# A change to a kernel

A Trainium2 kernel in raw Bass. Each change is traced through the code before it is run; then its result is given, and at the end why.

## The inputs

From the reference program:

~~~python
kernel_name = 'mk_perceiver_d1_seqx_r4_5a2f39'
~~~

The reference program's inputs, by name, type and shape:

~~~text
x: float32 [2, 256, 512]
ctx_2048: float32 [2, 4096, 512]
itok_BxS_0_1023: int32 [2, 256]
L0_xattn_W_kvc: float32 [512, 128]
L0_xattn_W_dq: float32 [512, 192]
L0_xattn_W_uq: float32 [192, 2048]
L0_xattn_W_qr: float32 [192, 1024]
L0_xattn_W_uk: float32 [128, 2048]
L0_xattn_W_kr: float32 [128, 64]
L0_xattn_W_uv: float32 [128, 2048]
L0_xattn_W_o: float32 [2048, 512]
L0_attn_Wq: float32 [512, 1024]
L0_attn_Wk: float32 [512, 512]
L0_attn_Wv: float32 [512, 512]
L0_attn_Wo: float32 [1024, 512]
L0_ffn_w_gate: float32 [1408, 512]
L0_ffn_w_up: float32 [1408, 512]
L0_ffn_w_down: float32 [512, 1408]
L0_ffn_up_reorder_index: int32 [512]
L0_ffn_down_reorder_index: int32 [1408]
~~~

## The kernel

This version passes the check below. Parts that the changes do not touch are left out, as marked.

~~~python
from contextlib import ExitStack
import numpy as np
import concourse.bass as bass
from concourse import mybir
F32 = mybir.dt.float32
BF16 = mybir.dt.bfloat16
I32 = mybir.dt.int32
U32 = mybir.dt.uint32
ALU = mybir.AluOpType
ACT = mybir.ActivationFunctionType
AX = mybir.AxisListType
P = 128
B, S, D = 2, 256, 512
LK = 4096
NT = B * S // P
TPB = S // P
DC = D // P
H, HD, KVC, QC, R = 16, 128, 128, 192, 64
QLO, QHI = P, QC - P
LOOKBACK = 8
WIN = LOOKBACK + 1
GQ = P // H
NG = P // GQ
GK = WIN * GQ
GN = 96
XSCALE = 1.0 / float(np.sqrt(np.float32(HD + R)))
NEG = -1e30
MB = 4
NH, NKV, AD = 16, 8, 64
REP = NH // NKV
SOFTCAP = 50.0
ASCALE = 256.0 ** -0.5
VW = 66
FI = 1408
NB = FI // P
FCH = [(0, 3), (3, 3), (6, 3), (9, 2)]
NCH = len(FCH)
FW = 3 * P
NPC = NB + D // P
THALF = [(0, 6), (6, 5)]
ROUND = 1.5 * 2.0 ** 14
FP8_MAX = 448.0
EPS = 1e-5
HG = 4
NP = H // 2
NHG = H // HG
PW = 3 * P
SMALL = 19264
QSTEPS = [[0, 0, 0, 0, 1, 1, 0, 0, 0, 0, 0]] + [[1, 1, 1, 0, 1, 1, 1, 1, 1, 1, 6]] * 2 + [[1, 1, 1, 0, 1, 1, 1, 1, 1, 0, 6]]
class Slot:
    def __init__(self, t, free, done, read):
        self.t, self.free, self.done, self.read = t, free, done, read
class Banks:
    def __init__(self, tensors, done, read):
        self.tensors, self.done, self.read = tensors, done, read
        self.n, self.n_done, self.n_read = 0, [0] * len(tensors), [0] * len(tensors)
        self.slots = {}
    def take(self, key):
        assert key not in self.slots, key
        i = self.n % len(self.tensors)
        self.n += 1
        free = (self.read[i], self.n_read[i])
        self.n_done[i] += 1
        self.n_read[i] += 1
        s = Slot(self.tensors[i], free, (self.done[i], self.n_done[i]), (self.read[i], self.n_read[i]))
        self.slots[key] = s
        return s
class Own:
    def __init__(self, sem):
        self.sem, self.n = sem, 0
    def inc(self, ins):
        self.n += 1
        ins.then_inc(self.sem, 1)
def on_act(kind, i):
    return i % 2 == 0
def units(i):
    return 4 if i % TPB else 2
def unit_no(i, u):
    return i // TPB * 6 + i % TPB * 2 + u
def qsteps(ti, place):
    first = sum(map(sum, QSTEPS[:ti])) + sum(QSTEPS[ti][:place])
    return range(first, first + QSTEPS[ti][place])
def qtops(ti, place):
    return [(j + 2) // 3 for j in qsteps(ti, place) if (j == 0 or j % 3 == 1) and (j + 2) // 3 < NPC]
def turned(ti, point):
    def out(t, place):
        return [j // 3 - 1 for j in qsteps(t, place) if j and j % 3 == 0]
    if point == 0:
        return out(ti - 1, 9)[1:] + out(ti - 1, 10)[1:] if ti else []
    if point == 5:
        return (out(ti, 9) + out(ti, 10))[:1]
    return [p for place in {1: (0, 1), 2: (2, 3), 3: (4, 5), 4: (6, 7, 8)}[point] for p in out(ti, place)]
def halves(p):
    return [(0, 2 * DC)] if p < NB else THALF
def chunk(i):
    return FCH[i][0] * P, FCH[i][1] * P
class Arena:
    def __init__(self, nc, at):
        self.nc, self.at = nc, at
    def put(self, name, shape, dt=F32):
        size = int(np.prod(shape[1:])) * (2 if dt == BF16 else 4)
        t = self.nc.alloc_sbuf_tensor_at(name, shape, dt, offset=self.at)
        self.at += (size + 31) // 32 * 32
        return t
def build(nc, a, out):
    with ExitStack() as es:
        T, A, V, G, SP = nc.tensor, nc.scalar, nc.vector, nc.gpsimd, nc.sync
        def sem(name):
            return es.enter_context(nc.semaphore(name))
        banks = Banks([es.enter_context(nc.psum_tensor(f"ps{i}", [P, 512], F32)) for i in range(7)],
                      [sem(f"s_ps_done{i}") for i in range(7)], [sem(f"s_ps_read{i}") for i in range(7)])
        obank = Banks([es.enter_context(nc.psum_tensor("psO", [P, 512], F32))], [sem("s_po_done")], [sem("s_po_read")])
        at, ot_at = banks.slots, obank.slots
        m = Arena(nc, (nc.sbuf_base + 31) // 32 * 32)
        ident, identb = m.put("ident", [P, P]), m.put("identb", [P, P], BF16)
        x1, tab = m.put("x1", [P, NT * D]), m.put("tab", [P, NT * P])
        half, st, st_s = m.put("half", [P, 1]), m.put("st", [P, 12]), m.put("st_s", [P, 12])
        hN, hT = m.put("hN", [P, D]), m.put("hT", [P, D])
        segi = m.put("segi", [P, NT], I32)
        seg, beg, upos, bstart, qrow = (m.put(n, [P, NT]) for n in ("seg", "beg", "upos", "bstart", "qrow"))
# ... lines 121 to 135 left out
        gq, uq_hi = m.put("gq", [P, NP * PW]), m.put("uq_hi", [P, NP * P])
# ... lines 137 to 141 left out
        pat, mtmp = m.put("pat", [P, 2 * GK]), m.put("mtmp", [P, 2 * GK])
        msk = m.put("msk", [P, MB * GN], BF16)
# ... lines 144 to 209 left out
        qrows = nc.dram_tensor("q_rows", (NB, P, 2 * D), BF16).ap()
        qdown = nc.dram_tensor("q_down", (DC, P, FI), BF16).ap()
        scales = nc.dram_tensor("q_scales", (2 * NB + D // P, P), F32).ap()
        ld = {n: sem("s_ld_" + n) for n in (
            "ident", "segi", "bstart", "pat", "wdq", "x1", "tab", "wkvc", "wkr", "wqr", "wq", "wk", "wv", "wao", "tri", "cg", "kt9", "qrow", "qtab", "di",
            "qwg", "qwu", "qwd", "wsg", "wsu", "wsd")}
        ld_w = [{n: sem(f"s_ld_{n}{g}") for n in ("uq_lo", "uq_hi", "uk", "uv", "wo")} for g in range(NHG)]
        ld_wr, ld_wd = [sem(f"s_ld_wr{i}") for i in range(3)], [sem(f"s_ld_wd{i}") for i in range(3)]
        put_wb, put_sc = [sem(f"s_put_wb{i}") for i in range(3)], sem("s_put_sc")
        stored = sem("s_stored")
        s_var, s_rstd, s_hN = sem("s_var"), sem("s_rstd"), sem("s_hN")
        s_var_s, s_rstd_s, s_hN_s = sem("s_var_s"), sem("s_rstd_s"), sem("s_hN_s")
        s_var_f, s_rstd_f, s_xscale = sem("s_var_f"), sem("s_rstd_f"), sem("s_xscale")
        s_idx, s_eg, s_zero, s_msk = sem("s_idx"), sem("s_eg"), sem("s_zero"), sem("s_msk")
        s_wqs, s_wkj, s_exp, s_rec, s_prob = (sem(n) for n in ("s_wqs", "s_wkj", "s_exp", "s_rec", "s_prob"))
        s_identb, s_v1, s_srot, s_sn = sem("s_identb"), sem("s_v1"), sem("s_srot"), sem("s_sn")
        s_px, s_tri = sem("s_px"), sem("s_tri")
        s_wtop, s_wmag, s_wadd, s_wout, s_wsc = (sem(n) for n in ("s_wtop", "s_wmag", "s_wadd", "s_wout", "s_wsc"))
        s_xtop, s_xmag, s_xq = sem("s_xtop"), sem("s_xmag"), sem("s_xq")
        s_silu, s_gated = sem("s_silu"), sem("s_gated")
        s_ttop, s_tmag, s_tq, s_ot = sem("s_ttop"), sem("s_tmag"), sem("s_tq"), sem("s_ot")
        dve, act = Own(sem("s_dve_own")), Own(sem("s_act_own"))
        def take(key, ring=banks):
            ps = ring.take(key)
            if ps.free[1]:
                T.wait_ge(*ps.free)
            return ps
        def by_hq(buf, h0, n, step=1):
            return buf[:].rearrange("p (q h) -> p h q", h=H)[:, h0:h0 + (n - 1) * step + 1:step, :]
        def gq_lo(h):
            return gq[:, h // 2 * PW + h % 2 * P:h // 2 * PW + (h % 2 + 1) * P]
        def wq_lo(h):
            return wqr_lo[:, h * P:(h + 1) * P]
        def wq_hi(h):
            return wqr_hi[h % 2 * QHI:(h % 2 + 1) * QHI, h // 2 * P:(h // 2 + 1) * P]
        def gq_hi(h):
            return gq[h % 2 * QHI:(h % 2 + 1) * QHI, h // 2 * PW + 2 * P:(h // 2 + 1) * PW]
        def matmuls(parts):
            for o, terms in parts:
                for n, (l, rh) in enumerate(terms):
                    ins = T.matmul(o, l, rh, start=n == 0, stop=n == len(terms) - 1)
            return ins
        def pe_query_transposes(j):
            g = 2 * j // HG
            ps = take(("uq", j))
            for i, k in enumerate(("uq_lo", "uq_lo", "uq_hi")):
                if 2 * j % HG == 0 and i != 1:
                    T.wait_ge(ld_w[g][k], 16 if k == "uq_lo" else 32)
                src = uq_lo[:, (2 * j + i) * HD:(2 * j + i + 1) * HD] if i < 2 else uq_hi[:, j * P:(j + 1) * P]
                ins = T.transpose(ps.t[:, i * P:(i + 1) * P], src, ident[:])
            ins.then_inc(ps.done[0], 1)
            ps = take(("uk", j))
            if 2 * j % HG == 0:
                T.wait_ge(ld_w[g]["uk"], 16)
            for i in range(2):
                ins = T.transpose(ps.t[:, i * P:(i + 1) * P], uk[:, (2 * j + i) * HD:(2 * j + i + 1) * HD], ident[:])
            ins.then_inc(ps.done[0], 1)
        def pe_query_fold(j):
            t = tw[j % 2]
            ps = take(("g", j))
            T.wait_ge(*at["uq", j].read)
            T.wait_ge(*at["uk", j].read)
            for i in range(2):
                T.matmul(ps.t[:, i * P:(i + 1) * P], t[:, i * P:(i + 1) * P], t[:, PW + i * P:PW + (i + 1) * P], start=True, stop=True)
            for i in range(2):
                ins = T.matmul(ps.t[i * QHI:(i + 1) * QHI, 2 * P:PW], t[:, 2 * P + i * QHI:2 * P + (i + 1) * QHI],
                               t[:, PW + i * P:PW + (i + 1) * P], start=True, stop=True, tile_position=(0, i * QHI))
            ins.then_inc(ps.done[0], 1)
        def pe_value_transposes(g):
            ps = take(("uv", g))
            T.wait_ge(ld_w[g]["uv"], 16)
            for i in range(HG):
                h = g * HG + i
                ins = T.transpose(ps.t[:, i * P:(i + 1) * P], uv[:, h * HD:(h + 1) * HD], ident[:])
            ins.then_inc(ps.done[0], 1)
        def pe_output_fold(g):
            T.wait_ge(*at["uv", g].read)
            T.wait_ge(ld_w[g]["wo"], 16)
            for i in range(HG):
                ps = take(("vo", g * HG + i))
                T.matmul(ps.t[:], uvT[g % 2][:, i * HD:(i + 1) * HD], wo[g][:, i * D:(i + 1) * D],
                         start=True, stop=True).then_inc(ps.done[0], 1)
        def pe_h_transpose(key, made, no):
            ps = take(key)
            T.wait_ge(made, no + 1)
            for k in range(DC):
                ins = T.transpose(ps.t[:, k * P:(k + 1) * P], hN[:, k * P:(k + 1) * P], ident[:])
            ins.then_inc(ps.done[0], 1)
        def pe_window_transposes(ti, s):
            for jj in range(3):
                ps = take(("wt", ti, 3 * s + jj))
                for k in range(DC):
                    o = (3 * s + jj) * D + k * P
                    ins = T.transpose(ps.t[:, k * P:(k + 1) * P], cg[:, o:o + P], ident[:])
                ins.then_inc(ps.done[0], 1)
        def pe_key_latents(ti, s):
            ps = take(("kl", ti, s))
            for jj in range(3):
                T.wait_ge(*at["wt", ti, 3 * s + jj].read)
            cb = ct[(3 * ti + s) % 2]
            matmuls([(ps.t[:, 0:3 * P], [(wkvc[:, k * KVC:(k + 1) * KVC], cb[:, k * 3 * P:(k + 1) * 3 * P])
                                         for k in range(DC)])]).then_inc(ps.done[0], 1)
        def pe_output_projection(ti, turn):
            po = take(("xo", ti), obank)
            if ti == 0:
                T.wait_ge(*at["vo", H - 2].read)
                T.wait_ge(*at["vo", H - 1].read)
            for n in range(4):
                T.wait_ge(*at["oc", ti, n].read)
            ov = oc[:].rearrange("p (q h) -> p h q", h=H)
            for h in range(H):
                if turn and h == H // 2:
                    pe_turn(turned(ti + 1, 4))
                ins = T.matmul(po.t[:], ov[:, h, :], vo[:, h * D:(h + 1) * D], start=h == 0, stop=h == H - 1)
            ins.then_inc(po.done[0], 1)
            if turn:
                pe_turn(turned(ti + 1, 5))
        def pe_turn(pieces):
            for p in pieces:
                T.wait_ge(s_wout, p + 1)
                T.wait_ge(s_identb, 1)
                for n, (o, blocks) in enumerate(halves(p)):
                    ps = take(("wq", p, n))
                    pb = ps.t[:].bitcast(BF16)
                    for j in range(blocks):
                        ins = T.transpose(pb[:, j * P:(j + 1) * P], wm[p % 3][:, (o + j) * P:(o + j + 1) * P], identb[:])
                    ins.then_inc(ps.done[0], 1)
        def pe_cross(ti):
# ... lines 338 to 401 left out
            for s in range(3):
                T.wait_ge(*at["kr", ti, s].read)
            T.wait_ge(s_msk, ti + 1)
            if ti == 0:
                T.wait_ge(s_eg, 1)
                T.wait_ge(s_zero, 2)
            for n in range(4):
                ps = take(("sc", ti, n))
                matmuls([(ps.t[:, i * GN:(i + 1) * GN],
                          [(eg[:, g % (NG // MB) * P:(g % (NG // MB) + 1) * P], msk[:, g // (NG // MB) * GN:(g // (NG // MB) + 1) * GN]),
                           (qa[:, g * P:(g + 1) * P], kc[:, g * GK:g * GK + GN]),
                           (qr[:, g * P:(g + 1) * P], kr[:, g * GK:g * GK + GN])])
                         for i, g in enumerate(range(4 * n, 4 * n + 4))]).then_inc(ps.done[0], 1)
            if ti == NT - 1:
                pe_h_transpose(("shT", 0), s_hN_s, 0)
            if ti:
                pe_output_projection(ti - 1, True)
            else:
                pe_turn(turned(0, 4) + turned(0, 5))
            for n in range(4):
                T.wait_ge(*at["kn", ti, n].read)
            pe_weights_transposed(ti, 0)
            for n in range(4):
                if n < 3:
                    pe_weights_transposed(ti, n + 1)
                ps = take(("oc", ti, n))
                T.wait_ge(*at["pT", ti, n].read)
                q = pt[n % 2]
                matmuls([(ps.t[:, i * P:(i + 1) * P], [(kn[:, (4 * n + i) * P:(4 * n + i + 1) * P],
                                                        q[:, i * P:(i + 1) * P])]) for i in range(4)]).then_inc(ps.done[0], 1)
        def pe_weights_transposed(ti, n):
            ps = take(("pT", ti, n))
            T.wait_ge(s_prob, 4 * ti + n + 1)
            for i in range(4):
                ins = T.transpose(ps.t[0:GK, i * P:(i + 1) * P], pr[n][:, i * GK:(i + 1) * GK], ident[:])
            ins.then_inc(ps.done[0], 1)
        def pe_project_queries(i, n):
            ps = take(("sq", i, n))
            if i == 0 and n == 0:
                T.wait_ge(ld["wq"], 16)
            matmuls([(ps.t[:], [(hT[:, k * P:(k + 1) * P], wq[:, k * 1024 + n * 512:k * 1024 + (n + 1) * 512])
                                for k in range(DC)])]).then_inc(ps.done[0], 1)
        def pe_project_keys(i):
            ps = take(("sk", i))
            T.wait_ge(*at["shT", i].read)
            if i == 0:
                T.wait_ge(ld["wk"], 16)
            matmuls([(ps.t[:], [(hT[:, k * P:(k + 1) * P], wk[:, k * 512:(k + 1) * 512]) for k in range(DC)])]).then_inc(ps.done[0], 1)
        def pe_project_values(i):
            ps = take(("sv", i))
            if i == 0:
                T.wait_ge(ld["wv"], 16)
            matmuls([(ps.t[:], [(hT[:, k * P:(k + 1) * P], wv[:, k * 512:(k + 1) * 512]) for k in range(DC)])]).then_inc(ps.done[0], 1)
# ... lines 455 to 467 left out
        def unit_blocks(i, u):
            if i % TPB:
                return [(kh, kt) for kh in (2 * u, 2 * u + 1) for kt in (i - 1, i)]
            return [(kh, i) for kh in range(4 * u, 4 * u + 4)]
# ... lines 472 to 499 left out
        def pe_attention_transposes(i):
            for n in range(2):
                ps = take(("yT", i, n))
                T.wait_ge(*at["y", i, 3].read)
                for j in range(4):
                    ins = T.transpose(ps.t[:, j * P:(j + 1) * P], yn[:, (4 * n + j) * P:(4 * n + j + 1) * P], ident[:])
                ins.then_inc(ps.done[0], 1)
        def pe_attention_out(i):
            ps = take(("so", i))
            if i == 0:
                T.wait_ge(ld["wao"], 16)
            for n in range(2):
                T.wait_ge(*at["yT", i, n].read)
            matmuls([(ps.t[:], [(yT[:, k * P:(k + 1) * P], wao[:, k * D:(k + 1) * D]) for k in range(8)])]).then_inc(ps.done[0], 1)
        def pe_x_transposes(i):
            ps = take(("xq", i))
            T.wait_ge(s_xq, i + 1)
            pb = ps.t[:].bitcast(BF16)
            for k in range(DC):
                ins = T.transpose(pb[:, k * P:(k + 1) * P], xq[:, k * P:(k + 1) * P], identb[:])
            ins.then_inc(ps.done[0], 1)
        def pe_ffn_in(i):
            for c in range(NCH):
                o, n = chunk(c)
                for key, qw in (("pg", qwg), ("pu", qwu)):
                    ps = take((key, i, c))
                    T.wait_ge(*at["xq", i].read)
                    if i == 0 and c == 0:
                        T.wait_ge(ld["qwg" if key == "pg" else "qwu"], 16)
                    wv_ = qw[:].rearrange("p (c k f) -> p c k f", c=NB, k=DC)
                    matmuls([(ps.t[:, 0:n], [(xqT[:, k * P:(k + 1) * P], wv_[:, o // P:(o + n) // P, k, :])
                                             for k in range(DC)])]).then_inc(ps.done[0], 1)
        def pe_t_transposes(i):
            for n, (o, blocks) in enumerate(THALF):
                ps = take(("tq", i, n))
                T.wait_ge(s_tq, 2 * i + n + 1)
                pb = ps.t[:].bitcast(BF16)
                for j in range(blocks):
                    ins = T.transpose(pb[:, j * P:(j + 1) * P], tq[:, (o + j) * P:(o + j + 1) * P], identb[:])
                ins.then_inc(ps.done[0], 1)
        def pe_ffn_out(i):
            po = take(("pd", i), obank)
            if i == 0:
                T.wait_ge(ld["qwd"], 16)
            for n in range(2):
                T.wait_ge(*at["tq", i, n].read)
            wv_ = qwd[:].rearrange("p (c k f) -> p c k f", c=DC, k=NB)
            matmuls([(po.t[:], [(tqT[:, k * P:(k + 1) * P], wv_[:, :, k, :]) for k in range(NB)])]).then_inc(po.done[0], 1)
        def tensor_program():
            T.wait_ge(ld["ident"], 16)
            pe_query_transposes(0)
            for j in range(NP):
                if j + 1 < NP:
                    pe_query_transposes(j + 1)
                pe_query_fold(j)
            pe_value_transposes(0)
            pe_output_fold(0)
            for ti in range(NT):
                pe_cross(ti)
# ... lines 559 to 632 left out
        def copy_out(dst, ps, src):
            A.wait_ge(*ps.done)
            A.activation(dst, src, ACT.Copy).then_inc(ps.read[0], 1)
        def act_swap():
            hf = R // 2
            A.wait_ge(ld["wqr"], 48)
            for w in (wqr_lo, wqr_hi):
                v = w[:].rearrange("p (h c d) -> p h c d", c=2, d=R)
                A.activation(v[:, :, 1, 0:hf], v[:, :, 0, hf:R], ACT.Copy)
                ins = A.activation(v[:, :, 1, hf:R], v[:, :, 0, 0:hf], ACT.Copy)
            ins.then_inc(s_wqs, 1)
        def act_query_fold(j):
            if j >= 2:
                A.wait_ge(*at["g", j - 2].done)
            copy_out(tw[j % 2][:, 0:PW], at["uq", j], at["uq", j].t[:, 0:PW])
            copy_out(tw[j % 2][:, PW:], at["uk", j], at["uk", j].t[:, 0:2 * P])
        def act_output_fold(g):
            if g >= 2:
                A.wait_ge(*at["vo", (g - 1) * HG - 1].done)
            copy_out(uvT[g % 2][:], at["uv", g], at["uv", g].t[:])
            for h in range(g * HG, (g + 1) * HG, 2):
                copy_out(vo[:, h * D:(h + 1) * D], at["vo", h], at["vo", h].t[:])
        def act_cross(ti):
# ... lines 656 to 678 left out
            if ti == 0:
                A.wait_ge(s_zero, 2)
            for s in range(3):
                ps = at["kr", ti, s]
# ... lines 683 to 699 left out
                A.activation(pr[n][:], pr[n][:], ACT.Exp, scale=XSCALE).then_inc(s_exp, 1)
                if n:
                    act_quant(qtops(ti, 5 + n))
            if ti == NT - 1:
                A.wait_ge(*at["qc", NT - 1].done)
                copy_out(hT[:], at["shT", 0], at["shT", 0].t[:])
            act_turned(turned(ti, 4))
            late = [p + 3 for p in turned(ti, 5)]
            act_quant([p for p in qtops(ti, 9) + qtops(ti, 10) if p not in late])
            act_turned(turned(ti, 5))
            for n in range(4):
                ps = at["pT", ti, n]
                if n >= 2:
                    A.wait_ge(*at["oc", ti, n - 2].done)
                copy_out(pt[n % 2][0:GK, :], ps, ps.t[0:GK, :])
            act_quant([p for p in qtops(ti, 9) + qtops(ti, 10) if p in late])
        def act_quant(pieces):
            for p in pieces:
                segs, e = (2, 2 * D) if p < NB else (1, FI)
                w, s, n = wr[p % 3], wst[p % 3], e // segs
                A.wait_ge(s_wtop, p + 1)
                for k in range(segs):
                    act.inc(A.activation(w[:, k * n:(k + 1) * n], w[:, k * n:(k + 1) * n], ACT.Copy, scale=s[:, 4 + k:5 + k]))
                if p >= 3:
                    A.wait_ge(put_wb[p % 3], 16 * (p // 3))
                A.wait_ge(act.sem, act.n)
                A.activation(wm[p % 3][:, 0:e], w[:, 0:e], ACT.Abs, scale=2.0 ** 20).then_inc(s_wmag, 1)
        def act_turned(pieces):
            for p in pieces:
                last = at["wq", p, len(halves(p)) - 1]
                A.wait_ge(*last.done)
                for n, (o, blocks) in enumerate(halves(p)):
                    ps = at["wq", p, n]
                    copy_out(wm[p % 3][:, o * P:(o + blocks) * P], ps, ps.t[:].bitcast(BF16)[:, 0:blocks * P])
        def act_h_transposed(i):
            A.wait_ge(*at["sv", i - 1].done)
            copy_out(hT[:], at["shT", i], at["shT", i].t[:])
        def act_project_values(i):
            ps = at["sv", i]
            copy_out(v1[i][:].rearrange("p (h w) -> p h w", w=VW)[:, :, 0:AD], ps, ps.t[:].rearrange("p (h d) -> p h d", h=NKV))
        def act_project_transposes(i):
            if i >= 2:
                A.wait_ge(*at["s", i - 2, units(i - 2) - 1, 1].done)
            copy_out(kT[i % 3][:, 0:512], at["skT", i, 0], at["skT", i, 0].t[:])
            copy_out(qT[i % 2][:, 0:512], at["sqT", i, 0], at["sqT", i, 0].t[:])
# ... lines 745 to 759 left out
        def act_attention_out(i):
            if i:
                A.wait_ge(*at["so", i - 1].done)
            copy_out(yT[:, 0:512], at["yT", i, 0], at["yT", i, 0].t[:])
        def act_x_magnitude(i):
            A.wait_ge(s_xtop, i + 1)
            if i:
                A.wait_ge(s_xq, i)
            A.activation(xm[:], xf[:], ACT.Abs, scale=xs[i % 2][:, 4:5]).then_inc(s_xmag, 1)
        def act_x_transposed(i):
            if i:
                A.wait_ge(*at["pu", i - 1, NCH - 1].done)
            copy_out(xqT[:], at["xq", i], at["xq", i].t[:].bitcast(BF16)[:, 0:D])
        def act_silu(i):
            for c in range(NCH):
                n = chunk(c)[1]
                A.wait_ge(*at["pg", i, c].read)
                A.activation(g[c][:, 0:n], g[c][:, 0:n], ACT.Silu).then_inc(s_silu, 1)
        def act_t_magnitude(i):
            A.wait_ge(s_ttop, i + 1)
            if i:
                A.wait_ge(s_tq, 2 * i)
            for o, blocks in THALF:
                e = slice(o * P, (o + blocks) * P)
                A.activation(tm[:, e], t[:, e], ACT.Abs, scale=ts[i % 2][:, 4:5]).then_inc(s_tmag, 1)
        def act_t_transposed(i):
            if i:
                A.wait_ge(*ot_at["pd", i - 1].done)
            for n, (o, blocks) in enumerate(THALF):
                ps = at["tq", i, n]
                copy_out(tqT[:, o * P:(o + blocks) * P], ps, ps.t[:].bitcast(BF16)[:, 0:blocks * P])
# ... lines 791 to 847 left out
        def copy_in(dst, ps, src):
            V.wait_ge(*ps.done)
            V.tensor_copy(dst, src).then_inc(ps.read[0], 1)
        def dve_layer_norm(xin, st, hN, var, rstd, made, no):
            dve.inc(V.bn_stats(st[:, 0:6], xin))
            V.wait_ge(dve.sem, dve.n)
            dve.inc(V.bn_aggr(st[:, 6:8], st[:, 0:6]))
            V.wait_ge(dve.sem, dve.n)
            V.tensor_scalar(st[:, 8:9], st[:, 7:8], EPS, None, ALU.add).then_inc(var, 1)
            V.wait_ge(rstd, no + 1)
            V.tensor_scalar(hN[:], xin, st[:, 6:7], st[:, 9:10], ALU.subtract, ALU.mult).then_inc(made, 1)
        def dve_rope(ps, heads, cs, sn_, ra_, rb_, signal):
            hf = AD // 2
            xv = ps.t[:, 0:heads * AD].rearrange("p (h d) -> p h d", h=heads)
            av = ra_[:, 0:heads * AD].rearrange("p (h d) -> p h d", h=heads)
            bv = rb_[:, 0:heads * AD].rearrange("p (h d) -> p h d", h=heads)
            V.wait_ge(*ps.done)
            V.tensor_tensor(av, xv, cs.unsqueeze(1).to_broadcast([P, heads, AD]), ALU.mult).then_inc(signal, 1)
            V.tensor_tensor(bv[:, :, 0:hf], xv[:, :, hf:2 * hf], sn_[:, 0:hf].unsqueeze(1).to_broadcast([P, heads, hf]),
                            ALU.mult).then_inc(signal, 1)
            V.tensor_tensor(bv[:, :, hf:2 * hf], xv[:, :, 0:hf], sn_[:, hf:2 * hf].unsqueeze(1).to_broadcast([P, heads, hf]),
                            ALU.mult).then_inc(ps.read[0], 1)
        def dve_output_projection(ti):
            xin, po = x1[:, ti * D:(ti + 1) * D], ot_at["xo", ti]
            V.wait_ge(*po.done)
            V.tensor_tensor(xin, po.t[:], xin, ALU.add).then_inc(po.read[0], 1)
        def dve_indices():
            V.wait_ge(ld["segi"], 16)
            V.wait_ge(ld["bstart"], 16)
            dve.inc(V.tensor_copy(seg[:], segi[:]))
            V.wait_ge(dve.sem, dve.n)
            dve.inc(V.tensor_scalar(beg[:], seg[:], -float(LOOKBACK), 0.0, ALU.add, ALU.max))
            V.wait_ge(dve.sem, dve.n)
            dve.inc(V.tensor_scalar(beg[:], beg[:], float(LK - WIN), None, ALU.min))
            V.wait_ge(dve.sem, dve.n)
            V.tensor_tensor(idxc[:], beg[:], bstart[:], ALU.add).then_inc(s_idx, 1)
            V.wait_ge(ld["qrow"], 16)
            V.tensor_tensor(idxq[:], qrow[:], beg[:], ALU.subtract).then_inc(s_idx, 1)
            dve.inc(V.tensor_tensor(upos[:], seg[:], beg[:], ALU.subtract))
            V.wait_ge(ld["ident"], 16)
            dve.inc(V.tensor_reduce(mtmp[:, 0:P // MB], ident[:].rearrange("p (b q) -> p q b", b=MB), AX.X, ALU.add))
            V.wait_ge(dve.sem, dve.n)
            V.tensor_copy(eg[:].rearrange("p (q h) -> p q h", h=H), mtmp[:, 0:P // MB].unsqueeze(2).to_broadcast([P, P // MB, H])).then_inc(s_eg, 1)
        def dve_key_rotations():
            wv4 = wkj[:].rearrange("p (j c d) -> p j c d", c=2, d=R)
            tv = kt9[:].rearrange("p (j c d) -> p j c d", c=2, d=R)
            V.wait_ge(ld["wkr"], 48)
            V.wait_ge(ld["kt9"], 16)
            for c in range(2):
                dve.inc(V.tensor_tensor(wv4[:, :, c, :], tv[:, :, c, :], wkr[:, c * R:(c + 1) * R].unsqueeze(1).to_broadcast([P, WIN, R]),
                                        ALU.mult))
            V.wait_ge(dve.sem, dve.n)
            dve.inc(V.tensor_tensor(wv4[:, :, 0, :], wv4[:, :, 0, :], wv4[:, :, 1, :], ALU.add))
            V.wait_ge(dve.sem, dve.n)
            V.tensor_copy(wv4[:, :, 1, :], wv4[:, :, 0, :]).then_inc(s_wkj, 1)
        def dve_output_fold(g):
            for h in range(g * HG + 1, (g + 1) * HG, 2):
                copy_in(vo[:, h * D:(h + 1) * D], at["vo", h], at["vo", h].t[:])
        def dve_cross(ti):
            for s in range(4):
                if s == 1:
                    xin = x1[:, ti * D:(ti + 1) * D]
                    if ti:
                        V.wait_ge(*at["hT", ti - 1].done)
                    else:
                        V.wait_ge(ld["x1"], 16)
                    dve_layer_norm(xin, st, hN, s_var, s_rstd, s_hN, ti)
                if s < 3:
# ... lines 916 to 922 left out
                                    ps.t[:].rearrange("p (k q) -> p k q", k=DC))
                if s:
                    ps = at["kl", ti, s - 1]
                    if ti:
                        V.wait_ge(*at["kn", ti - 1, 3].done)
                    copy_in(kc[:, 0:NG * GK].rearrange("p (g j q) -> p j g q", g=NG, j=WIN)[:, 3 * s - 3:3 * s], ps,
                            ps.t[:, 0:3 * P].rearrange("p (j g q) -> p j g q", j=3, g=NG))
                dve_quant(ti, s)
            if ti == 0:
                for g in range(1, NHG):
                    dve_output_fold(g)
                V.wait_ge(ld["pat"], 16)
            else:
                V.wait_ge(*at["sc", ti - 1, 3].done)
            uc = upos[:, ti:ti + 1]
            V.tensor_scalar(mtmp[:, 0:GK], pat[:, GK:], uc, NEG, ALU.is_gt, ALU.mult)
            dve.inc(V.tensor_scalar(mtmp[:, GK:], pat[:, GK:], uc, -float(LOOKBACK), ALU.subtract, ALU.is_lt))
            V.wait_ge(dve.sem, dve.n)
            dve.inc(V.scalar_tensor_tensor(mtmp[:, GK:], mtmp[:, GK:], NEG, mtmp[:, 0:GK], ALU.mult, ALU.add))
            V.wait_ge(dve.sem, dve.n)
            if ti == 0:
                V.wait_ge(s_zero, 1)
            for b in range(MB):
                r = slice(b * P // MB, (b + 1) * P // MB)
                ins = V.tensor_tensor(msk[r, b * GN:b * GN + GK], mtmp[r, GK:], pat[r, 0:GK], ALU.add)
            ins.then_inc(s_msk, 1)
            if ti == 0:
                dve_key_rotations()
                V.wait_ge(*at["qtabT"].read)
            for n in range(4):
                ps = at["qr", ti, n]
                V.wait_ge(*ps.done)
                V.tensor_tensor(by_hq(qr, 8 * (n // 2) + n % 2, 4, 2), ps.t[:].rearrange("p (h q) -> p h q", h=4),
                                qtabT[:, ti * P:(ti + 1) * P].unsqueeze(1).to_broadcast([P, 4, P]), ALU.mult).then_inc(ps.read[0], 1)
                if n % 2:
                    dve_quant(ti, 4 + n // 2)
            for n in (1, 3):
# ... lines 960 to 963 left out
            for n in range(4):
# ... lines 965 to 971 left out
                V.wait_ge(dve.sem, dve.n)
                V.tensor_tensor(pv, sv, s[:, 0:4].unsqueeze(2).to_broadcast([P, 4, GK]), ALU.subtract).then_inc(ps.read[0], 1)
                dve_quant(ti, 6 + n)
                V.wait_ge(s_exp, 4 * ti + n + 1)
# ... lines 976 to 986 left out
        def dve_piece_top(p):
# ... lines 988 to 998 left out
            dve.inc(V.reciprocal(s[:, 2:2 + segs], s[:, 0:segs]))
            V.tensor_scalar(wsc[:, o:o + segs], s[:, 0:segs], -1.0 / FP8_MAX, None, ALU.mult).then_inc(s_wsc, 1)
            V.wait_ge(dve.sem, dve.n)
            V.tensor_scalar(s[:, 4:4 + segs], s[:, 2:2 + segs], FP8_MAX, None, ALU.mult).then_inc(s_wtop, 1)
        def dve_piece_round(p):
            e = 2 * D if p < NB else FI
            w, x = wr[p % 3][:, 0:e], wm[p % 3][:, 0:e]
            V.wait_ge(s_wmag, p + 1)
            V.scalar_tensor_tensor(w, x, 1.5 * 2.0 ** 14, w, ALU.max, ALU.add).then_inc(s_wadd, 1)
        def dve_piece_out(p):
            e = 2 * D if p < NB else FI
            w, x = wr[p % 3][:, 0:e], wm[p % 3][:, 0:e]
            V.wait_ge(s_wadd, p + 1)
            V.scalar_tensor_tensor(x, x, 1.5 * 2.0 ** 14, w, ALU.max, ALU.subtract).then_inc(s_wout, 1)
        def dve_quant(ti, place):
            for j in qsteps(ti, place):
                if j == 0:
                    dve_piece_top(0)
                elif j % 3 == 1 and (j + 2) // 3 < NPC:
                    dve_piece_top((j + 2) // 3)
                elif j % 3 == 2:
                    dve_piece_round((j - 1) // 3)
                elif j % 3 == 0:
                    dve_piece_out((j - 1) // 3)
        def dve_self_norm(i):
            if i:
                V.wait_ge(*at["shT", i - 1].done)
            else:
                V.wait_ge(*at["hT", NT - 1].done)
            dve_layer_norm(x1[:, i * D:(i + 1) * D], st_s, hN, s_var_s, s_rstd_s, s_hN_s, i)
        def dve_self_rope(i, n):
            cos, sin = tab[:, i * P:i * P + AD], tab[:, i * P + AD:i * P + 2 * AD]
            j = 3 * i + n
            if j >= 2:
                V.wait_ge(s_sn, j - 1)
            dve_rope(at["sq", i, n - 1] if n else at["sk", i], 8, cos, sin, sa[j % 2], sbb[j % 2], s_srot)
        def dve_project_transposes(i):
            if i >= 2:
                V.wait_ge(*at["s", i - 2, units(i - 2) - 1, 1].done)
            copy_in(kT[i % 3][:, 512:1024], at["skT", i, 1], at["skT", i, 1].t[:])
            copy_in(qT[i % 2][:, 512:1024], at["sqT", i, 1], at["sqT", i, 1].t[:])
        def dve_values(i, pair):
            y, rd = at["y", i, pair], rden[pair % 2]
            if i and pair == 0:
                V.wait_ge(*at["yT", i - 1, 1].done)
            V.wait_ge(*y.done)
            yv = y.t[:, 0:2 * REP * VW].rearrange("p (h w) -> p h w", w=VW)
            dve.inc(V.reciprocal(rd[:], y.t[:, AD:AD + (2 * REP - 1) * VW + 1:VW]))
            V.wait_ge(dve.sem, dve.n)
            V.tensor_tensor(yn[:, pair * 256:(pair + 1) * 256].rearrange("p (h d) -> p h d", d=AD), yv[:, :, 0:AD],
                            rd[:].unsqueeze(2).to_broadcast([P, 2 * REP, AD]), ALU.mult).then_inc(y.read[0], 1)
        def dve_attention_out(i):
            if i:
                V.wait_ge(*at["so", i - 1].done)
            copy_in(yT[:, 512:1024], at["yT", i, 1], at["yT", i, 1].t[:])
        def dve_attention_add(i):
            ps, xo = at["so", i], x1[:, i * D:(i + 1) * D]
            V.wait_ge(*ps.done)
            V.tensor_tensor(xo, ps.t[:], xo, ALU.add).then_inc(ps.read[0], 1)
# ... lines 1058 to 1083 left out
        def dve_x_round(i):
            V.wait_ge(s_xmag, i + 1)
            V.wait_ge(s_xscale, i + 1)
            dve.inc(V.scalar_tensor_tensor(xy[:], xm[:], ROUND, xy[:], ALU.max, ALU.add))
            if i:
                V.wait_ge(*at["xq", i - 1].done)
            V.wait_ge(dve.sem, dve.n)
            V.scalar_tensor_tensor(xq[:], xm[:], ROUND, xy[:], ALU.max, ALU.subtract).then_inc(s_xq, 1)
        def dve_up(i):
# ... lines 1093 to 1098 left out
            for c in range(NCH):
# ... lines 1100 to 1104 left out
                V.scalar_tensor_tensor(g[c][:, 0:n], ps.t[:, 0:n], xs[i % 2][:, 3:4], wsg[:, o:o + n],
                                       ALU.mult, ALU.mult).then_inc(ps.read[0], 1)
                ps = at["pu", i, c]
                V.wait_ge(*ps.done)
                V.scalar_tensor_tensor(t[:, o:o + n], ps.t[:, 0:n], xs[i % 2][:, 3:4], wsu[:, o:o + n],
                                       ALU.mult, ALU.mult).then_inc(ps.read[0], 1)
        def dve_gates(i):
            for c in range(NCH):
                o, n = chunk(c)
                V.wait_ge(s_silu, NCH * i + c + 1)
                V.wait_ge(*at["pu", i, c].read)
                V.tensor_tensor(t[:, o:o + n], t[:, o:o + n], g[c][:, 0:n], ALU.mult).then_inc(s_gated, 1)
                V.wait_ge(s_gated, NCH * i + c + 1)
                dve.inc(V.tensor_reduce(tops[:, c:c + 1], t[:, o:o + n], AX.X, ALU.max, apply_absolute_value=True))
        def dve_t_top(i):
# ... lines 1120 to 1127 left out
            V.wait_ge(dve.sem, dve.n)
            V.tensor_scalar(w[:, 4:5], w[:, 3:4], FP8_MAX * 2.0 ** 20, None, ALU.mult).then_inc(s_ttop, 1)
            dve.inc(V.tensor_scalar(w[:, 1:2], w[:, 3:4], FP8_MAX, None, ALU.mult))
            dve.inc(V.tensor_scalar(w[:, 2:3], w[:, 0:1], -1.0 / FP8_MAX, None, ALU.mult))
        def dve_t_round(i):
# ... lines 1133 to 1135 left out
            for n, (o, blocks) in enumerate(THALF):
# ... lines 1137 to 1144 left out
                V.wait_ge(dve.sem, dve.n)
                V.scalar_tensor_tensor(tq[:, e], tm[:, e], ROUND, y, ALU.max, ALU.subtract).then_inc(s_tq, 1)
        def dve_finish(i):
            po, xin = ot_at["pd", i], x1[:, i * D:(i + 1) * D]
            if i:
                V.wait_ge(stored, 16 * i)
            else:
                V.wait_ge(ld["wsd"], 16)
            V.wait_ge(*po.done)
            V.scalar_tensor_tensor(ot[:], po.t[:], ts[i % 2][:, 2:3], wsd[:], ALU.mult, ALU.mult).then_inc(po.read[0], 1)
            V.wait_ge(*po.read)
            V.tensor_tensor(ot[:], ot[:], xin, ALU.add).then_inc(s_ot, 1)
        def vector_program():
            dve_indices()
            V.wait_ge(ld["ident"], 16)
            V.tensor_copy(identb[:], ident[:]).then_inc(s_identb, 1)
            for j in range(NP):
                ps = at["g", j]
                copy_in(gq[:, j * PW:(j + 1) * PW], ps, ps.t[:, 0:PW])
            dve_output_fold(0)
            for ti in range(NT):
                dve_cross(ti)
            dve_self_rope(0, 0)
            dve_self_rope(0, 1)
            dve_self_rope(0, 2)
            dve_self_norm(1)
            dve_output_projection(NT - 1)
            dve_project_transposes(0)
            dve_self_rope(1, 0)
# ... lines 1174 to 1235 left out
            dve_finish(2)
            dve_t_round(3)
            dve_finish(3)
        def pool_rstd(st, var, rstd, no):
            G.wait_ge(var, no + 1)
            G.tensor_tensor(st[:, 9:10], st[:, 8:9], half[:], ALU.pow).then_inc(rstd, 1)
        def pool_gather(ti):
            if ti == 0:
                G.wait_ge(s_idx, 2)
            else:
                G.wait_ge(*at["wt", ti - 1, 8].done)
            G.indirect_dma_start(cg[:], None, a["ctx"].rearrange("b s d -> (b s) d"),
                                 bass.IndirectOffsetOnAxis(ap=idxc[:, ti:ti + 1], axis=0)).then_inc(ld["cg"], 16)
        def pool_cross(ti):
            pool_rstd(st, s_var, s_rstd, ti)
            if ti == 0:
                G.wait_ge(*at["vo", H - 1].done)
                G.memset(kr[:, NG * GK:], 0.0).then_inc(s_zero, 1)
                for p in range(3):
                    pool_rows(p)
# ... lines 1256 to 1263 left out
            for n in range(4):
                pv = pr[n][:].rearrange("p (g k) -> p g k", g=4)
                G.wait_ge(s_rec, 4 * ti + n + 1)
                G.tensor_tensor(pv, pv, sm[n][:, 8:12].unsqueeze(2).to_broadcast([P, 4, GK]), ALU.mult).then_inc(s_prob, 1)
            for place in range(6, 11):
                pool_quant(ti, place)
        def pool_rows(p):
            if p >= 3:
                G.wait_ge(s_wout, p - 2)
            else:
                G.wait_ge(ld["di"], 16)
            G.indirect_dma_start(wr[p % 3][:, 0:2 * D], None, a["w_gu"],
                                 bass.IndirectOffsetOnAxis(ap=di[:, p:p + 1], axis=0)).then_inc(ld_wr[p % 3], 16)
        def pool_quant(ti, place):
            for j in qsteps(ti, place):
                if j and j % 3 == 0 and j // 3 + 2 < NB:
                    pool_rows(j // 3 + 2)
        def pool_self_rope(i, n):
# ... lines 1282 to 1287 left out
            if n == 0:
                if i:
                    G.wait_ge(*at["skT", i - 1, 1].done)
                G.tensor_tensor(kn2[:].rearrange("p (h c d) -> p h c d", h=8, c=2), av.unsqueeze(2).to_broadcast([P, 8, 2, AD]),
                                bv.unsqueeze(2).to_broadcast([P, 8, 2, AD]), ALU.add).then_inc(s_sn, 1)
            else:
                if i:
                    G.wait_ge(*at["sqT", i - 1, n - 1].done)
                G.tensor_tensor(sn[:, (n - 1) * 512:n * 512], sa[j % 2][:], sbb[j % 2][:], ALU.add).then_inc(s_sn, 1)
        def pool_mask(i, u):
            no = unit_no(i, u)
            G.wait_ge(s_px, no + 1)
            if no == 0:
                G.wait_ge(ld["tri"], 16)
            if i % TPB:
                x = px[no % 3][:].rearrange("p (h k q) -> p h k q", k=2, q=P)[:, :, 1, :]
                G.tensor_tensor(x, x, tri[:].unsqueeze(1).to_broadcast([P, 4, P]), ALU.mult).then_inc(s_tri, 1)
            else:
                x = px[no % 3][:].rearrange("p (h q) -> p h q", q=P)
                G.tensor_tensor(x, x, tri[:].unsqueeze(1).to_broadcast([P, 8, P]), ALU.mult).then_inc(s_tri, 1)
        def gpsimd_program():
# ... lines 1309 to 1317 left out
            for t in pt:
                G.memset(t[:], 0.0)
            G.wait_ge(s_zero, 1)
            for ti in range(NT):
                pool_cross(ti)
# ... lines 1323 to 1357 left out
        def sp_down(p):
            SP.wait_ge(s_wout, p - 2)
            r = (p - NB) * P
            SP.dma_start(wr[p % 3][:], a["w_down"][r:r + P, :]).then_inc(ld_wd[p % 3], 16)
        def sp_piece(p):
            if NB <= p + 3 < NPC:
                SP.wait_ge(s_wout, p + 1)
                sp_down(p + 3)
            for n in range(len(halves(p))):
                SP.wait_ge(*at["wq", p, n].read)
            if p < NB:
                SP.dma_start(qrows[p], wm[p % 3][:, 0:2 * D]).then_inc(put_wb[p % 3], 16)
            else:
                SP.dma_start(qdown[p - NB], wm[p % 3][:]).then_inc(put_wb[p % 3], 16)
        def sp_heads(g):
            c = slice(g * HG * HD, (g + 1) * HG * HD)
            SP.dma_start(uv[:, c], a["W_uv"][:, c]).then_inc(ld_w[g]["uv"], 16)
            SP.dma_start(wo[g][:].rearrange("p (h d) -> p h d", h=HG), a["W_o"][c, :].rearrange("(h p) d -> p h d", p=HD)).then_inc(ld_w[g]["wo"], 16)
        def sync_program():
            SP.dma_start(ident[:], a["eye"]).then_inc(ld["ident"], 16)
            SP.dma_start(segi[:], a["itok"].rearrange("b (t p) -> p (b t)", p=P)).then_inc(ld["segi"], 16)
            SP.dma_start(bstart[:], a["bstart"]).then_inc(ld["bstart"], 16)
            SP.dma_start(qrow[:], a["qrow"]).then_inc(ld["qrow"], 16)
            for g in range(NHG):
                c = slice(g * HG * HD, (g + 1) * HG * HD)
                SP.dma_start(uq_lo[:, c], a["W_uq"][0:QLO, c]).then_inc(ld_w[g]["uq_lo"], 16)
                hi = a["W_uq"][QLO:QC, c].rearrange("r (j i n) -> r i j n", i=2, n=HD)
                for i in range(2):
                    SP.dma_start(uq_hi[i * QHI:(i + 1) * QHI, g * HG * HD // 2:(g + 1) * HG * HD // 2].rearrange("r (j n) -> r j n", n=HD),
                                 hi[:, i]).then_inc(ld_w[g]["uq_hi"], 16)
            sp_heads(0)
            SP.dma_start(wkvc[:].rearrange("p (k n) -> p k n", k=DC), a["W_kvc"].rearrange("(k p) n -> p k n", p=P)).then_inc(ld["wkvc"], 16)
            SP.dma_start(x1[:].rearrange("p (t d) -> p t d", t=NT), a["x"].rearrange("b (t p) d -> p (b t) d", p=P)).then_inc(ld["x1"], 16)
            sp_heads(1)
            SP.dma_start(di[:], a["d_idx"].rearrange("(c p) -> p c", p=P)).then_inc(ld["di"], 16)
            SP.dma_start(pat[:], a["pat"]).then_inc(ld["pat"], 16)
            sp_heads(2)
            wd = wdq[:].rearrange("p (k n) -> p k n", k=DC)
            SP.dma_start(wd[:, :, 0:QC], a["W_dq"].rearrange("(k p) n -> p k n", p=P)).then_inc(ld["wdq"], 16)
            SP.dma_start(wd[:, :, QC:], a["W_dq"][:, QLO:QC].rearrange("(k p) n -> p k n", p=P)).then_inc(ld["wdq"], 16)
# ... lines 1398 to 1466 left out
        "qrow": (LK + tiles[None, :] % TPB * P + q[:, None]).astype(f),
        "pat": np.concatenate([own, place], axis=1).astype(f),
        "bstart": np.broadcast_to((tiles // TPB * LK).astype(f), (P, NT)).copy(),
    }
NAMES = {
# ... lines 1472 to 1478 left out
def kernel(**inputs):
# ... lines 1480 to 1485 left out
    a = {k[3:]: nc.dram_tensor(k, v.shape, mybir.dt.from_np(v.dtype), kind="ExternalInput").ap()
         for k, v in arrays.items()}
    out = nc.dram_tensor("out_0", (B, S, D), F32, kind="ExternalOutput").ap()
# ... lines 1489 to 1492 left out
~~~

## The check

Each version is built for the chip and then run in the instruction-level simulator with its race detector on. The run must end, and the outputs must be finite and agree with the reference within bounds. A version can fail by a data race, a semaphore race, a deadlock, NaN or inf, wrong values, a read of memory that it has not written, or a refusal by the build. The simulator fills memory that was never written with NaN and refuses most reads of bytes that still belong to an earlier tile.

## Change 1, to the kernel above

~~~diff
--- before.py
+++ after.py
@@ -42,6 +42,7 @@
 FP8_MAX = 448.0
 EPS = 1e-5
 HG = 4
+WARM = 6
 NP = H // 2
 NHG = H // HG
 PW = 3 * P
@@ -223,6 +224,7 @@
         s_idx, s_eg, s_zero, s_msk = sem("s_idx"), sem("s_eg"), sem("s_zero"), sem("s_msk")
         s_wqs, s_wkj, s_exp, s_rec, s_prob = (sem(n) for n in ("s_wqs", "s_wkj", "s_exp", "s_rec", "s_prob"))
         s_identb, s_v1, s_srot, s_sn = sem("s_identb"), sem("s_v1"), sem("s_srot"), sem("s_sn")
+        s_warm = sem("s_warm")
         s_px, s_tri = sem("s_px"), sem("s_tri")
         s_wtop, s_wmag, s_wadd, s_wout, s_wsc = (sem(n) for n in ("s_wtop", "s_wmag", "s_wadd", "s_wout", "s_wsc"))
         s_xtop, s_xmag, s_xq = sem("s_xtop"), sem("s_xmag"), sem("s_xq")
@@ -322,8 +324,6 @@
                     pe_turn(turned(ti + 1, 4))
                 ins = T.matmul(po.t[:], ov[:, h, :], vo[:, h * D:(h + 1) * D], start=h == 0, stop=h == H - 1)
             ins.then_inc(po.done[0], 1)
-            if turn:
-                pe_turn(turned(ti + 1, 5))
         def pe_turn(pieces):
             for p in pieces:
                 T.wait_ge(s_wout, p + 1)
@@ -417,12 +417,14 @@
             if ti:
                 pe_output_projection(ti - 1, True)
             else:
-                pe_turn(turned(0, 4) + turned(0, 5))
+                pe_turn(turned(0, 4))
             for n in range(4):
                 T.wait_ge(*at["kn", ti, n].read)
             pe_weights_transposed(ti, 0)
+            pe_weights_transposed(ti, 1)
+            pe_turn(turned(ti, 5))
             for n in range(4):
-                if n < 3:
+                if 0 < n < 3:
                     pe_weights_transposed(ti, n + 1)
                 ps = take(("oc", ti, n))
                 T.wait_ge(*at["pT", ti, n].read)
@@ -545,7 +547,14 @@
                 T.wait_ge(*at["tq", i, n].read)
             wv_ = qwd[:].rearrange("p (c k f) -> p c k f", c=DC, k=NB)
             matmuls([(po.t[:], [(tqT[:, k * P:(k + 1) * P], wv_[:, :, k, :]) for k in range(NB)])]).then_inc(po.done[0], 1)
+        def pe_warm():
+            ps = take("warm")
+            T.wait_ge(s_warm, 1)
+            for n in range(WARM):
+                ins = T.matmul(ps.t[:, 0:P], hN[:, 0:P], hN[:, 0:P], start=True, stop=True)
+            ins.then_inc(ps.done[0], 1)
         def tensor_program():
+            pe_warm()
             T.wait_ge(ld["ident"], 16)
             pe_query_transposes(0)
             for j in range(NP):
@@ -706,9 +715,10 @@
             act_turned(turned(ti, 4))
             late = [p + 3 for p in turned(ti, 5)]
             act_quant([p for p in qtops(ti, 9) + qtops(ti, 10) if p not in late])
-            act_turned(turned(ti, 5))
             for n in range(4):
                 ps = at["pT", ti, n]
+                if n == 2:
+                    act_turned(turned(ti, 5))
                 if n >= 2:
                     A.wait_ge(*at["oc", ti, n - 2].done)
                 copy_out(pt[n % 2][0:GK, :], ps, ps.t[0:GK, :])
@@ -883,7 +893,8 @@
             V.tensor_tensor(idxc[:], beg[:], bstart[:], ALU.add).then_inc(s_idx, 1)
             V.wait_ge(ld["qrow"], 16)
             V.tensor_tensor(idxq[:], qrow[:], beg[:], ALU.subtract).then_inc(s_idx, 1)
-            dve.inc(V.tensor_tensor(upos[:], seg[:], beg[:], ALU.subtract))
+            V.tensor_tensor(upos[:], seg[:], beg[:], ALU.subtract)
+        def dve_selection():
             V.wait_ge(ld["ident"], 16)
             dve.inc(V.tensor_reduce(mtmp[:, 0:P // MB], ident[:].rearrange("p (b q) -> p q b", b=MB), AX.X, ALU.add))
             V.wait_ge(dve.sem, dve.n)
@@ -903,6 +914,19 @@
         def dve_output_fold(g):
             for h in range(g * HG + 1, (g + 1) * HG, 2):
                 copy_in(vo[:, h * D:(h + 1) * D], at["vo", h], at["vo", h].t[:])
+        def dve_mask(ti):
+            uc = upos[:, ti:ti + 1]
+            V.tensor_scalar(mtmp[:, 0:GK], pat[:, GK:], uc, NEG, ALU.is_gt, ALU.mult)
+            dve.inc(V.tensor_scalar(mtmp[:, GK:], pat[:, GK:], uc, -float(LOOKBACK), ALU.subtract, ALU.is_lt))
+            V.wait_ge(dve.sem, dve.n)
+            dve.inc(V.scalar_tensor_tensor(mtmp[:, GK:], mtmp[:, GK:], NEG, mtmp[:, 0:GK], ALU.mult, ALU.add))
+            V.wait_ge(dve.sem, dve.n)
+            if ti == 0:
+                V.wait_ge(s_zero, 1)
+            for b in range(MB):
+                r = slice(b * P // MB, (b + 1) * P // MB)
+                ins = V.tensor_tensor(msk[r, b * GN:b * GN + GK], mtmp[r, GK:], pat[r, 0:GK], ALU.add)
+            ins.then_inc(s_msk, 1)
         def dve_cross(ti):
             for s in range(4):
                 if s == 1:
@@ -929,25 +953,16 @@
                             ps.t[:, 0:3 * P].rearrange("p (j g q) -> p j g q", j=3, g=NG))
                 dve_quant(ti, s)
             if ti == 0:
-                for g in range(1, NHG):
-                    dve_output_fold(g)
+                dve_output_fold(1)
                 V.wait_ge(ld["pat"], 16)
             else:
                 V.wait_ge(*at["sc", ti - 1, 3].done)
-            uc = upos[:, ti:ti + 1]
-            V.tensor_scalar(mtmp[:, 0:GK], pat[:, GK:], uc, NEG, ALU.is_gt, ALU.mult)
-            dve.inc(V.tensor_scalar(mtmp[:, GK:], pat[:, GK:], uc, -float(LOOKBACK), ALU.subtract, ALU.is_lt))
-            V.wait_ge(dve.sem, dve.n)
-            dve.inc(V.scalar_tensor_tensor(mtmp[:, GK:], mtmp[:, GK:], NEG, mtmp[:, 0:GK], ALU.mult, ALU.add))
-            V.wait_ge(dve.sem, dve.n)
+            dve_mask(ti)
             if ti == 0:
-                V.wait_ge(s_zero, 1)
-            for b in range(MB):
-                r = slice(b * P // MB, (b + 1) * P // MB)
-                ins = V.tensor_tensor(msk[r, b * GN:b * GN + GK], mtmp[r, GK:], pat[r, 0:GK], ALU.add)
-            ins.then_inc(s_msk, 1)
+                dve_output_fold(2)
+                dve_key_rotations()
+                dve_output_fold(3)
             if ti == 0:
-                dve_key_rotations()
                 V.wait_ge(*at["qtabT"].read)
             for n in range(4):
                 ps = at["qr", ti, n]
@@ -1155,12 +1170,15 @@
             V.wait_ge(*po.read)
             V.tensor_tensor(ot[:], ot[:], xin, ALU.add).then_inc(s_ot, 1)
         def vector_program():
-            dve_indices()
+            V.memset(hN[:], 0.0).then_inc(s_warm, 1)
             V.wait_ge(ld["ident"], 16)
             V.tensor_copy(identb[:], ident[:]).then_inc(s_identb, 1)
+            dve_selection()
             for j in range(NP):
                 ps = at["g", j]
                 copy_in(gq[:, j * PW:(j + 1) * PW], ps, ps.t[:, 0:PW])
+                if j == 2:
+                    dve_indices()
             dve_output_fold(0)
             for ti in range(NT):
                 dve_cross(ti)
@@ -1242,6 +1260,7 @@
         def pool_gather(ti):
             if ti == 0:
                 G.wait_ge(s_idx, 2)
+                G.wait_ge(ld_w[NHG - 1]["uq_hi"], 32)
             else:
                 G.wait_ge(*at["wt", ti - 1, 8].done)
             G.indirect_dma_start(cg[:], None, a["ctx"].rearrange("b s d -> (b s) d"),
@@ -1374,17 +1393,19 @@
             SP.dma_start(uv[:, c], a["W_uv"][:, c]).then_inc(ld_w[g]["uv"], 16)
             SP.dma_start(wo[g][:].rearrange("p (h d) -> p h d", h=HG), a["W_o"][c, :].rearrange("(h p) d -> p h d", p=HD)).then_inc(ld_w[g]["wo"], 16)
         def sync_program():
-            SP.dma_start(ident[:], a["eye"]).then_inc(ld["ident"], 16)
-            SP.dma_start(segi[:], a["itok"].rearrange("b (t p) -> p (b t)", p=P)).then_inc(ld["segi"], 16)
-            SP.dma_start(bstart[:], a["bstart"]).then_inc(ld["bstart"], 16)
-            SP.dma_start(qrow[:], a["qrow"]).then_inc(ld["qrow"], 16)
             for g in range(NHG):
                 c = slice(g * HG * HD, (g + 1) * HG * HD)
                 SP.dma_start(uq_lo[:, c], a["W_uq"][0:QLO, c]).then_inc(ld_w[g]["uq_lo"], 16)
+                if g == 0:
+                    SP.dma_start(ident[:], a["eye"]).then_inc(ld["ident"], 16)
                 hi = a["W_uq"][QLO:QC, c].rearrange("r (j i n) -> r i j n", i=2, n=HD)
                 for i in range(2):
                     SP.dma_start(uq_hi[i * QHI:(i + 1) * QHI, g * HG * HD // 2:(g + 1) * HG * HD // 2].rearrange("r (j n) -> r j n", n=HD),
                                  hi[:, i]).then_inc(ld_w[g]["uq_hi"], 16)
+                if g == 1:
+                    SP.dma_start(segi[:], a["itok"].rearrange("b (t p) -> p (b t)", p=P)).then_inc(ld["segi"], 16)
+                    SP.dma_start(bstart[:], a["bstart"]).then_inc(ld["bstart"], 16)
+                    SP.dma_start(qrow[:], a["qrow"]).then_inc(ld["qrow"], 16)
             sp_heads(0)
             SP.dma_start(wkvc[:].rearrange("p (k n) -> p k n", k=DC), a["W_kvc"].rearrange("(k p) n -> p k n", p=P)).then_inc(ld["wkvc"], 16)
             SP.dma_start(x1[:].rearrange("p (t d) -> p t d", t=NT), a["x"].rearrange("b (t p) d -> p (b t) d", p=P)).then_inc(ld["x1"], 16)
~~~

### Trace

1. Hunks in order.
- `WARM = 6` is added, and a new semaphore `s_warm`.
- `pe_output_projection` loses `pe_turn(turned(ti + 1, 5))`. `pe_cross` now issues `pe_weights_transposed(ti, 0)`, `(ti, 1)` and then `pe_turn(turned(ti, 5))`, with `if 0 < n < 3` in the loop. This touches the order of `pT`, `wq` and `oc` in the seven-bank ring.
- `pe_warm` is new: `take("warm")`, a wait on `s_warm`, six matmuls of `hN[:, 0:P]` into 128 columns, one increment of `ps.done`. It is called first in `tensor_program`.
- `act_cross`: `act_turned(turned(ti, 5))` moves to just before the `pT` copy of n=2.
- `dve_indices` is split: `upos` loses its `dve.inc`, and `dve_selection` makes `eg`.
- `dve_mask` is factored out. The folds for g=2,3 move after the mask, around `dve_key_rotations`.
- `vector_program`: memset of `hN`, then `identb`, selection, and `dve_indices` after `gq` copy j=2.
- `pool_gather(0)` also waits for the last `uq_hi`.
- `sync_program`: the order of early loads changes.

2. Operands of the warm matmuls. Does PE read `hN` unwritten? `V.memset(hN[:], 0.0).then_inc(s_warm, 1)` is the first DVE instruction and `T.wait_ge(s_warm, 1)` precedes the matmuls. Both operands are fp32 [128,128] in SBUF and the output is 512 bytes per partition of a 2 KiB bank. Legal and written. Each matmul has `start=True`, so it overwrites.

3. Can layer norm 0 overwrite `hN` under the warm matmuls? DVE must first pass `V.wait_ge(*ps.done)` for `("g", 0)`, an increment that PE makes after the warm ones. The Trainium skill's page on TensorE says matmuls complete in program order. The write is ordered.

4. Banks bookkeeping of `"warm"`. `take` computes `free = (self.read[i], self.n_read[i])`, then adds one to both `n_done[i]` and `n_read[i]`. For `"warm"`: n=0, bank 0, free=(read0, 0), no wait; afterwards n_done[0]=1, n_read[0]=1. The slot's obligation is one increment of done0 and one of read0. The done increment comes from `ins.then_inc(ps.done[0], 1)`. Who makes the read0 increment? The name `"warm"` appears only in `pe_warm`. The diff adds no `copy_out`, `copy_in` or other `then_inc(ps.read[0], 1)` for it; the only new DVE increment goes to `s_warm`. Unchanged left-out lines cannot name a slot that did not exist before.

5. The following takes, run by hand:
- `pe_query_transposes(0)`: `("uq",0)` bank 1, `("uk",0)` bank 2.
- loop j=0: `pe_query_transposes(1)`: `("uq",1)` bank 3, `("uk",1)` bank 4; then `pe_query_fold(0)`: `("g",0)` bank 5.
- loop j=1: `pe_query_transposes(2)`: `("uq",2)` bank 6, then `("uk",2)` with n=7, 7 % 7 = 0, bank 0.
For `("uk",2)`, free = (read0, 1). As `ps.free[1]` is 1, PE executes `T.wait_ge(s_ps_read0, 1)`.

6. Can any other reader raise read0 to 1? Readers increment the read semaphore of their own slot. The earlier data slots lie on banks 1 to 6. The first data slot on bank 0 is `("uk",2)` itself, whose reader `act_query_fold(2)` does `A.wait_ge(*ps.done)` with done0 target 2. The warm group supplied only 1; the second increment follows the transposes that stand behind PE's wait. PE waits for read0, and ACT for done0. Every later bank-0 reader also waits for a done0 count of at least 2. This is a closed cycle independent of timing.

7. How the others stop. ACT copies `uq` 0, `uk` 0, `uq` 1, `uk` 1. For j=2, `A.wait_ge(*at["g", 0].done)` passes, `uq` 2 is copied from bank 6, then ACT stops at `uk` 2. DVE copies `gq` j=0 from bank 5, then waits for `("g",1)`, which PE never issues since it follows the stalled take. `dve_indices` sits after j=2, so `s_idx` stays 0 and `pool_gather(0)` never starts.

8. Does something fail before the stall? `ident` is awaited by PE and DVE before their reads. `uq_lo` has its own semaphore per g, awaited at i=0 with 16, and `uq_hi` with 32 for its two loads, both counts being full ones. The moved `segi`, `bstart` and `qrow` loads keep one semaphore each. `dve_selection` has its wait between reduce and copy. `tw[0]` reuse waits for `("g",0).done`. The printed lines show no earlier race.

9. `upos` without an increment: is it stale for `dve_mask(0)`? The vector skill page warns that a pipeline drain is no visibility fence and that a semaphore removes the hazard. Layer norm 0, between the two, has `dve.inc(V.bn_stats(...))` and `V.wait_ge(dve.sem, dve.n)`, a wait on a later instruction in a strict FIFO queue. That closes it; `upos` would have landed by the mask.

10. The late transposes, had the run reached them. PE order: `pT` 0, `pT` 1, piece, `oc` 0, `pT` 2. ACT order: `pT` 0, `pT` 1, `act_turned`, wait for `oc` 0, `pT` 2. ACT copies the piece before anything that depends on `oc` 0, so the two orders match and no cycle appears. `pe_turn` keeps its wait `s_wout >= p + 1`, and ACT keeps the late `act_quant` behind the turn.

11. The deferred folds g=2,3 depend on where `pe_cross` places `pe_output_fold`; those lines are left out, so nothing is claimed about them.

12. Weighing. The one certain fault is the missing release of the `"warm"` slot: the eighth take of the ring waits for read0 to reach 1, and only the data behind that wait could raise it. It is met in the prologue on every schedule, before the gather or any cross tile. The forecast is a deadlock, with PE held at `("uk",2)`, ACT at its copy, and DVE at `("g",1)`.

Verdict before the run: it deadlocks (chance of passing: 3 in 100).

### Result

The version deadlocked.

~~~text
DeadlockException: Deadlock detected!
simulate(): machine quiescent with 8 timeline(s) still parked — deadlock:
  Core 0: ACT waits for PE, PE waits for ACT.
  Core 0: ACT is stuck at I-2804 (Activation, kernel.py:644): s_ps_done0 (Sem100) is 1 and must be >= 2. PE I-213 (Matmult, kernel.py:267) would add 1, but comes 2 instructions after I-211, where PE is stuck; 50 more instructions would add to it.
  Core 0: PE is stuck at I-211 (EventSemaphore, just before kernel.py:267): s_ps_read0 (Sem107) is 0 and must be >= 1. ACT I-2804 (Activation, kernel.py:644) would add 1, but ACT is stuck at it; 50 more instructions would add to it.
  Core 0: PL is stuck at I-4661 (EventSemaphore, just before kernel.py:1266): s_idx (Sem182) is 0 and must be >= 2. DVE I-3470 (TensorTensor, kernel.py:893) would add 1, but comes 6 instructions after I-3459, where DVE is stuck; 1 more instruction would add to it.
  Core 0: SP is stuck at I-4902 (DMACopy, kernel.py:1420): s_ps_done3 (Sem103) is 1 and must be >= 4. PE I-227 (Matmult, kernel.py:267) would add 1, but comes 12 instructions after I-211, where PE is stuck; 50 more instructions would add to it.
  Core 0: DVE is stuck at I-3459 (TensorCopy, kernel.py:860): s_ps_done1 (Sem101) is 1 and must be >= 2. PE I-220 (Matmult, kernel.py:277) would add 1, but comes 7 instructions after I-211, where PE is stuck; 50 more instructions would add to it.
~~~

## Trying a fix

Steps 4 to 6 found this fault: s_ps_read0 at 0 is the unreleased "warm" slot, and s_ps_done0 at 1 its only completion. The result needs no reader, so the warm matmuls should borrow psO outside the counted rings; no other added take lacks a release.

~~~diff
--- before.py
+++ after.py
@@ -549,9 +549,8 @@
             matmuls([(po.t[:], [(tqT[:, k * P:(k + 1) * P], wv_[:, :, k, :]) for k in range(NB)])]).then_inc(po.done[0], 1)
         def pe_warm():
-            ps = take("warm")
+            warm = obank.tensors[0]
             T.wait_ge(s_warm, 1)
             for n in range(WARM):
-                ins = T.matmul(ps.t[:, 0:P], hN[:, 0:P], hN[:, 0:P], start=True, stop=True)
-            ins.then_inc(ps.done[0], 1)
+                T.matmul(warm[:, 0:P], hN[:, 0:P], hN[:, 0:P], start=True, stop=True)
         def tensor_program():
             pe_warm()
~~~

Slot ("uq",0) takes bank 0 again, and every ring count belongs to a slot with a reader. The "xo" matmuls overwrite psO later from the same in-order queue, starting with start=True. Layer norm 0 still writes hN only after ("g",0) is done. The remaining risk is a second fault behind the stall: the deferred folds, which meet left-out lines, the late transposes, or upos without its increment. A pass is likely. Chance of passing: 82 in 100.

The patched version passed the check.

The run confirms that the stall is gone and that no second fault lay behind it in the simulator; the patched version was not run on a chip. The patch cures the fault: the warm matmuls stay, outside the slot accounts, and give up only their own completion signal. That every ring slot has a reader rests partly on left-out lines. No other printed place needs mending.

## Why change 1 failed

The rule is in the code's `Banks.take`: every taken slot owes one done and one read increment, and the take that comes round to the same bank waits for the read. Before the change bank 0's first slot was `("uq", 0)`, and the `copy_out` in `act_query_fold(0)` paid its read.

A chip would hang too (not run), since the wait is a real semaphore wait that nothing can satisfy.

The trace in hindsight. The forecast was right. Steps 4 to 6 decided it and hold: the missing read increment, the wrap of the seven banks, and the closed cycle of PE and ACT. The message bears out step 7 as well, though that step passed over the left-out lines that order ACT's calls.

The un-incremented `upos` write of step 9 and the order of the late pieces in step 10 stand in the patched version, so the simulator accepts both there. Step 11 rested on left-out lines, and the patched version passes with the deferred folds too.

To carry over. When a change adds a take from a counted PSUM ring, as for a warm-up group, find who increments both its done and its read semaphore, then count takes to the wrap, where a missing release first blocks.
